# Two transformer layers with self-attention, cross-attention and feed-forward blocks

A Trainium2 kernel in raw Bass, and a series of changes to it. Each change is traced through the code, then its result is given.

The kernel runs its blocks one after another over 8 batches of 512 tokens; each block normalises the tokens, multiplies on the tensor engine and adds a residual. Values are split into a high and a low float32r half, the high half mostly written by the scalar engine and the low half by the vector engine or the pool, so that `product` accumulates three matmuls. In attention, score tiles run `LEAD` tiles ahead: the tensor engine fills `s_bank`, the vector engine takes the row maximum, the scalar engine forms the exponentials, the pool scales them, and the tensor engine transposes them and multiplies by V. The `JOBS` table slips projections and a later batch's layer norm between tiles. An `Events` object counts one kind of step per batch on a semaphore, and its `wait` orders the engines and the sync engine's DMAs.

## The inputs

The reference program's inputs, by name, type and shape:

~~~text
x: float32 [8, 512, 512]
ctx_768: float32 [8, 77, 384]
L0_xattn_ln1_w: float32 [512]
L0_xattn_ln1_b: float32 [512]
L0_xattn_ln2_w: float32 [384]
L0_xattn_ln2_b: float32 [384]
L0_xattn_ln3_w: float32 [512]
L0_xattn_ln3_b: float32 [512]
L0_xattn_Wq: float32 [512, 512]
L0_xattn_Wkv: float32 [384, 1024]
L0_xattn_Wproj: float32 [512, 512]
L0_xattn_bproj: float32 [512]
L0_xattn_W1: float32 [512, 2048]
L0_xattn_b1: float32 [2048]
L0_xattn_W2: float32 [2048, 512]
L0_xattn_b2: float32 [512]
L1_xattn_ln1_g: float32 [512]
L1_xattn_ln1_b: float32 [512]
L1_xattn_ln2_g: float32 [512]
L1_xattn_ln2_b: float32 [512]
L1_xattn_ln3_g: float32 [512]
L1_xattn_ln3_b: float32 [512]
L1_xattn_sa_wq: float32 [512, 512]
L1_xattn_sa_bq: float32 [512]
L1_xattn_sa_wk: float32 [512, 512]
L1_xattn_sa_bk: float32 [512]
L1_xattn_sa_wv: float32 [512, 512]
L1_xattn_sa_bv: float32 [512]
L1_xattn_sa_wo: float32 [512, 512]
L1_xattn_sa_bo: float32 [512]
L1_xattn_ca_wq: float32 [512, 512]
L1_xattn_ca_bq: float32 [512]
L1_xattn_ca_wk: float32 [512, 384]
L1_xattn_ca_bk: float32 [512]
L1_xattn_ca_wv: float32 [512, 384]
L1_xattn_ca_bv: float32 [512]
L1_xattn_ca_wo: float32 [512, 512]
L1_xattn_ca_bo: float32 [512]
L1_xattn_mlp_w1: float32 [2048, 512]
L1_xattn_mlp_b1: float32 [2048]
L1_xattn_mlp_w2: float32 [512, 2048]
L1_xattn_mlp_b2: float32 [512]
~~~

## The kernel

This version passes the check below. Parts that the changes do not touch are left out, as marked.

~~~python
from contextlib import ExitStack
import numpy as np
import concourse.bass as bass
from concourse import mybir
F32 = mybir.dt.float32
F32R = mybir.dt.float32r
ACT = mybir.ActivationFunctionType
ALU = mybir.AluOpType
AX = mybir.AxisListType
P = 128
B, S, D = 8, 512, 512
L, CTX = 77, 384
H, HD = 16, 32
HID = 4 * D
KT = D // P
CT = CTX // P
TT = S // P
G = H // 4
JT = HID // P
GL = 4 * L
SCALE = HD ** -0.5
EPS = 1e-5
S_BANKS = 3
COLS = [("L0_ln1_w", D), ("L0_ln1_b", D), ("L0_ln2_w", CTX), ("L0_ln2_b", CTX), ("L0_ln3_w", D), ("L0_ln3_b", D),
        ("L0_b1", HID), ("L1_ln1_g", D), ("L1_ln1_b", D), ("L1_ln2_g", D), ("L1_ln2_b", D), ("L1_ln3_g", D),
        ("L1_ln3_b", D), ("L1_sa_bq", D), ("L1_sa_bk", D), ("L1_sa_bv", D), ("L1_ca_bq", D), ("L1_ca_bk", D),
        ("L1_ca_bv", D), ("L1_mlp_b1", HID)]
COL_AT, NCOL = {}, 0
for _name, _n in COLS:
    COL_AT[_name] = (NCOL, _n // P)
    NCOL += _n // P
def s_before(s):
    return s - S_BANKS if s >= S_BANKS else (-1, -3, -2)[s]
class Events:
    def __init__(self, sem, per, unit=1):
        self.sem, self.per, self.unit = sem, per, unit
    def wait(self, eng, b, k, alone=None):
        v = b * (self.per * self.unit) + (k + 1) * self.unit
        if isinstance(v, int):
            if v > 0:
                eng.wait_ge(self.sem, v)
            return
        eng.wait_ge(self.sem, v)
        if alone is not None:
            eng.sem_inc(alone, 1)
    def up(self, instruction):
        instruction.then_inc(self.sem, self.unit)
class Names:
    pass
class Phase:
# ... lines 51 to 57 left out
    def sb(self, name, shape, dt=F32):
        return self.ctx.enter_context(self.nc.sbuf_tensor(f"{self.name}_{name}", shape, dt))
    def banks(self, name, n):
        return [self.ctx.enter_context(self.nc.psum_tensor(f"{self.name}_{name}{i}", [P, 512], F32)) for i in range(n)]
    def events(self, name, per=1, unit=1):
        self.sems.append(self.nc.alloc_semaphore(f"{self.name}_{name}"))
        return Events(self.sems[-1], per, unit)
# ... lines 65 to 70 left out
def pairs(eng, pro, body):
# ... lines 72 to 77 left out
    for par in range(2):
        body(B - 2 + par, par, par == 1)
def exists(b):
    return not isinstance(b, int) or 0 <= b < B
def static(b, value):
    return isinstance(b, int) and b == value
def f32(ap):
    return ap.bitcast(F32)
def flat(ap):
    return ap.rearrange("p a n -> p (a n)")
def product(nc, out, wh, wl, xh, xl, first, last):
    nc.tensor.matmul(out, wh, xh, start=first, stop=False)
    nc.tensor.matmul(out, wl, xh, start=False, stop=False)
    return nc.tensor.matmul(out, wh, xl, start=False, stop=last)
def add_hi(nc, hi, bank, bias):
    if bias is None:
        return nc.scalar.activation(hi, bank, ACT.Copy)
    return nc.scalar.activation(hi, bank, ACT.Identity, bias=bias)
def add_lo(nc, lo, hi, bank, bias):
    if bias is None:
        return nc.vector.tensor_tensor(lo, bank, f32(hi), ALU.subtract)
    return nc.vector.scalar_tensor_tensor(lo, bank, bias, f32(hi), ALU.add, ALU.subtract)
def diagonal(ap):
    return bass.AP(ap.tensor, ap.offset, [list(ap.ap[0]), [P + HD, 4], [1, HD]])
def weight_staging(ph, slots, parts=1):
# ... lines 103 to 109 left out
    return wt
def add_matrix(wt, w, hi, lo, scale=1.0, rows=2):
    v = w.rearrange("(c p) n -> p c n", p=P)
    for c in range(0, v.shape[1], rows):
        wt.chunks.append(([v[:, c:c + rows, :]], flat(hi[:, c:c + rows, :]), flat(lo[:, c:c + rows, :]), scale))
def load_weights(sp, wt, first, end):
    for i in range(first, end):
        wt.lo.wait(sp, i - wt.ns, 0)
        at = 0
        for source in wt.chunks[i][0]:
# ... lines 120 to 165 left out
def token_tiles(x):
    return x.rearrange("(b t p) d -> b t p d", b=B, p=P)
# ... lines 168 to 173 left out
def ln_eps(nc, x):
    return nc.gpsimd.tensor_scalar(x.ve[:, :], x.mv[:, :, 1], EPS, 1.0, ALU.add, ALU.mult)
# ... lines 176 to 196 left out
def feed_forward(nc, name, cst, x_in, x_out, ln_w, ln_b, w1, b1, w2, b2_row):
    with ExitStack() as ctx:
# ... lines 199 to 216 left out
        FIRST = 4
        block = ctx.enter_context(nc.Block())
        @block.sync
        def _(sp):
            def pro():
                for t in range(TT):
                    x.full[t].up(sp.dma_start(x.xs[:, t, :], x_old[0, t]))
                load_weights(sp, wt, 0, FIRST)
                x.bias_in.up(sp.dma_start(x.bias[:, :], b2_row.partition_broadcast(P)))
            def body(b, par, last):
                if not last:
                    if static(b, 0):
                        x.e_tr.wait(sp, 0, KT - 1)
                    for t in range(TT):
                        x.stored[t].wait(sp, b - 1, 0, ph.passed)
                        x.full[t].up(sp.dma_start(x.xs[:, t, :], x_old[b + 1, t]))
                if static(b, 0):
                    load_weights(sp, wt, FIRST, JT)
                x.e_tr.wait(sp, b if last else b + 1, KT - 1, ph.passed)
                for t in range(TT):
                    x.full[t].up(sp.dma_start(x.xs[:, t, :], x_old[b, t]))
                for t in range(TT):
                    x.e_res.wait(sp, b, t, ph.passed)
                    x.stored[t].up(sp.dma_start(x_new[b, t], x.xs[:, t, :]))
            pairs(sp, pro, body)
            for t in range(TT):
                x.stored[t].wait(sp, B - 1, 0)
# ... lines 244 to 288 left out
        def _(act):
            def gelu(b, j):
                e_f1.wait(act, b, j)
                e_gl.wait(act, b, j - 2)
                e_g.up(nc.scalar.activation(gf[:, j % 2, :], f1_bank[j % 2][:, :], ACT.Gelu, bias=b1[:, j:j + 1]))
                e_g.wait(act, b, j)
                if j == 0:
                    e_f2.wait(act, b, -1)
                elif j == 1:
                    e_acc.wait(act, b, -1)
                else:
                    e_f2.wait(act, b, j - 2)
                e_gh.up(nc.scalar.activation(gh[:, j % 2, :], gf[:, j % 2, :], ACT.Copy))
            def weights_hi(i):
                wt.full[i % wt.ns].wait(act, i // wt.ns, 0)
                wt.hi.up(weight_hi(nc, wt, i))
            def whole(n, c):
                x.e_tr.wait(act, n, c)
                x.e_hl.wait(act, n, c - x.temps)
                x.e_hf.up(ln_whole(nc, x, T_bank[c % 2], c))
            def pro():
                cst.wait_cols(act)
                weights_hi(0)
                for c in range(KT):
                    whole(0, c)
                weights_hi(1)
                gelu(0, 0)
            def body(b, par, last):
                for j in range(1, JT):
                    if static(b, 0) and j + 1 < JT:
                        weights_hi(j + 1)
                    gelu(b, j)
                    if 8 <= j < 12 and not last:
                        whole(b + 1, j - 8)
                if not last:
                    gelu(b + 1, 0)
            pairs(act, pro, body)
# ... lines 326 to 333 left out
            def stat(n, t):
                x.full[t].wait(dve, n, 0 if static(n, 0) else -1)
                x.e_st.up(ln_stats(nc, x, t))
            def aggregate(n):
                for t in range(TT):
                    x.e_st.wait(dve, n, t, ph.passed)
                    x.e_mv.up(ln_mean(nc, x, t))
            def normalise(n):
                x.e_rs.wait(dve, n, 0)
                for t in range(TT):
                    x.e_xn.up(ln_normalise(nc, x, t))
# ... lines 345 to 380 left out
        def _(pool):
            def layer_norm(n, par):
                x.e_mv.wait(pool, n, TT - 1, ph.passed)
                x.e_ve.up(ln_eps(nc, x))
                x.e_power.wait(pool, 0, 0)
                x.e_ve.wait(pool, n, 0)
                x.e_rs.up(ln_rsqrt(nc, x))
                for c in range(KT):
                    x.e_hh.wait(pool, n, c)
                    x.e_hl.up(ln_lo(nc, x, c, par))
            def pro():
                x.e_power.up(ln_power(nc, x))
                layer_norm(0, 0)
            def body(b, par, last):
                if not last:
                    layer_norm(b + 1, 1 - par)
                if static(b, 0):
                    x.bias_in.wait(pool, 0, 0)
                for t in range(TT):
                    x.full[t].wait(pool, b, 1 if last else 2)
                    x.e_xb.up(add_bias(nc, x, t))
            pairs(pool, pro, body)
def self_attention(nc, name, cst, x_in, x_out, ln_w, ln_b, wq, bq, wk, bk, wv, bv, wo, bo_row):
    with ExitStack() as ctx:
        ph = Phase(nc, ctx, name)
        W = {n: (ph.sb(f"{n}h", [P, KT, D], F32R), ph.sb(f"{n}l", [P, KT, D], F32R)) for n in ("wq", "wk", "wv", "wo")}
# ... lines 407 to 420 left out
        QK_CHUNKS, V_CHUNKS, CHUNKS = 4, 6, 8
        TILES = H * TT
        pj, s_bank, t_bank, o_bank = ph.banks("pj", 2), ph.banks("s", 3), ph.banks("t", 2), ph.banks("o", 1)[0]
        e_zero = ph.events("v_zero", 2)
        e_bqs = ph.events("bqs_set")
        e_v = ph.events("v", TT)
        e_vh, e_vl = ph.events("vh", TT), ph.events("vl", TT)
        e_vb = ph.events("vb", 2 * H)
        e_qk = ph.events("qk", 2 * G)
        e_qkh, e_qkl = ph.events("qkh", 2 * G), ph.events("qkl", 2 * G)
        e_stack = ph.events("stack", 2 * G, 16 * 8)
        e_s = ph.events("s", TILES)
        e_mx = ph.events("mx", TILES)
        e_ex = ph.events("ex", TILES)
        e_ri = ph.events("ri", TILES)
        e_pn = ph.events("pn", TILES)
        e_tp = ph.events("tp", TILES)
        e_ph, e_pl = ph.events("ph", TILES), ph.events("pl", TILES)
        e_pv = ph.events("pv", TILES)
        e_oh, e_ol = ph.events("oh", G), ph.events("ol", G)
        e_out = ph.events("out", TT)
        LEAD, LAG = 6, 2
        JOBS = {2: ("qk", 0, 1, 0), 4: ("qk", 0, 1, 1),
                7: ("O", -1, 0), 9: ("O", -1, 1), 12: ("O", -1, 2), 14: ("O", -1, 3),
                18: ("qk", 0, 2, 0), 21: ("qk", 0, 2, 1), 29: ("qk", 0, 3, 0), 34: ("qk", 0, 3, 1),
                36: ("T", 1, 0), 38: ("T", 1, 1), 40: ("T", 1, 2), 42: ("T", 1, 3),
                44: ("qk", 1, 0, 0), 46: ("qk", 1, 0, 1),
                51: ("V", 1, 0), 53: ("V", 1, 1), 56: ("V", 1, 2), 58: ("V", 1, 3)}
        def jobs(b, v, actions):
            if v in JOBS:
                kind, ahead, *which = JOBS[v]
                if exists(b + ahead):
                    actions[kind](b + ahead, *which)
        def tile(b, s):
            return (b, s) if s < TILES else (b + 1, s - TILES)
        block = ctx.enter_context(nc.Block())
        @block.sync
        def _(sp):
            def stacks(b, g):
                for i, n in enumerate("qk"):
                    e_qkl.wait(sp, b, 2 * g + i, ph.passed)
                    e_s.wait(sp, b, 4 * (g - 1) * TT - 1, ph.passed)
                    for j in range(4):
                        src = f32(parts[n][32 * j:32 * j + 32, :, :])
                        for half in range(2):
                            rows = src if n == "k" else src[:, half:half + 1, :].broadcast_to([HD, 2, S])
                            sp.dma_start(f32(stack[n][64 * half:64 * half + 64, g % 2, j, :]), rows)\
                              .then_inc(e_stack.sem, 16)
            def store(b):
                for t in range(TT):
                    x.e_res.wait(sp, b, t, ph.passed)
                    x.stored[t].up(sp.dma_start(x_new[b, t], x.xs[:, t, :]))
            def pro():
                for t in range(TT):
                    x.full[t].up(sp.dma_start(x.xs[:, t, :], x_old[0, t]))
                load_weights(sp, wt, 0, CHUNKS)
                x.bias_in.up(sp.dma_start(x.bias[:, :], bo_row.partition_broadcast(P)))
                stacks(0, 0)
            def body(b, last):
                stacks(b, 1)
                if static(b, 0):
                    x.e_tr.wait(sp, 0, KT - 1)
                else:
                    store(b - 1)
                if not last:
                    for t in range(TT):
                        x.stored[t].wait(sp, b - 1, 0, ph.passed)
                        x.full[t].up(sp.dma_start(x.xs[:, t, :], x_old[b + 1, t]))
                stacks(b, 2)
                stacks(b, 3)
                if last:
                    for t in range(TT):
                        x.stored[t].wait(sp, b - 1, 0)
                        x.full[t].up(sp.dma_start(x.xs[:, t, :], x_old[b, t]))
                    store(b)
                else:
                    x.e_tr.wait(sp, b + 1, KT - 1, ph.passed)
                    for t in range(TT):
                        x.full[t].up(sp.dma_start(x.xs[:, t, :], x_old[b, t]))
                    stacks(b + 1, 0)
            run(sp, pro, body)
            for t in range(TT):
                x.stored[t].wait(sp, B - 1, 0)
        @block.tensor
        def _(pe):
            def T(n, c):
# ... lines 507 to 511 left out
                x.e_tr.up(ln_transpose(nc, x, pj[c % 2], c, cst.ident[:, :]))
            def qk(b, g, i):
                if g == 0:
                    x.e_hl.wait(pe, b, KT - 1)
                elif g == 1:
                    e_vl.wait(pe, b, 2 + i)
# ... lines 518 to 527 left out
            def V(b, t):
                if static(b, 0):
                    wt.lo.wait(pe, V_CHUNKS - 1, 0)
                if t < 2:
                    e_qkl.wait(pe, b, t)
# ... lines 533 to 538 left out
                                   wl[:, c, :], c == 0, c == KT - 1)
                e_v.up(last)
            def scores(b, s):
                h, qt = s // TT, s % TT
                g, j = h // 4, h % 4
                if qt == 0 and j == 0:
                    e_stack.wait(pe, b, 2 * g + 1)
                e_ex.wait(pe, b, s_before(s))
                e_s.up(nc.tensor.matmul(s_bank[s % S_BANKS][:, :], stack["q"][:, g % 2, j, qt * P:(qt + 1) * P],
                                        stack["k"][:, g % 2, j, :], start=True, stop=True))
            def P_transposed(b, v):
                h, pair, kp = v // 4, v // 2 % 2, v % 2
                if kp == 0:
                    e_pn.wait(pe, b, v + 1)
                e_pl.wait(pe, b, v - 2)
                for k in range(2):
                    for q in range(2):
                        kt, qt = 2 * kp + k, 2 * pair + q
                        last = nc.tensor.transpose(t_bank[v % 2][:, (2 * k + q) * P:(2 * k + q + 1) * P],
                                                   Pr[:, h % 2, qt, kt * P:(kt + 1) * P], cst.ident[:, :])
                e_tp.up(last)
            def PV(b, v):
                h, pair, kp = v // 4, v // 2 % 2, v % 2
                g, j = h // 4, h % 4
                if v % 4 == 0:
                    e_vb.wait(pe, b, 2 * h + 1)
                if v % 16 == 0:
                    e_ol.wait(pe, b, g - 1)
                e_pl.wait(pe, b, v)
                for k in range(2):
                    kt, cols = 2 * kp + k, slice(2 * k * P, 2 * (k + 1) * P)
                    last = product(nc, o_bank[:, 2 * pair * P:2 * (pair + 1) * P], Vbh[:, kt, j, :], Vbl[:, kt, j, :],
                                   PTh[:, v % 2, cols], PTl[:, v % 2, cols], v % 16 == 0 and k == 0,
                                   v % 16 == 15 and k == 1)
                e_pv.up(last)
            def O(b, t, last=False):
                if t == 0:
                    e_ol.wait(pe, b, G - 1)
                if t >= 2:
                    x.e_res.wait(pe, b, t - 2)
# ... lines 579 to 588 left out
            def pro():
                cst.wait_ident(pe)
                for c in range(KT):
                    T(0, c)
                wt.lo.wait(pe, QK_CHUNKS - 1, 0)
                for i in range(2):
                    qk(0, 0, i)
                for t in range(TT):
                    V(0, t)
                for s in range(LEAD):
                    scores(0, s)
                wt.lo.wait(pe, CHUNKS - 1, 0)
            def body(b, last):
                for v in range(TILES):
# ... lines 603 to 606 left out
                    if v >= LAG:
                        PV(b, v - LAG)
                    elif not static(b, 0):
                        PV(b - 1, v - LAG + TILES)
                if last:
                    for v in range(TILES - LAG, TILES):
                        PV(b, v)
                    for t in range(TT):
                        O(b, t, last=True)
            run(pe, pro, body)
        @block.scalar
        def _(act):
            def qk_hi(b, g, i):
                e_qk.wait(act, b, 2 * g + i)
                e_stack.wait(act, b, 2 * (g - 1) + i)
                e_qkh.up(add_hi(nc, parts["qk"[i]][:, 0, :], pj[i][:, :], (bqs if i == 0 else bk)[:, g:g + 1]))
            def v_hi(b, t):
                e_v.wait(act, b, t)
                e_vb.wait(act, b, -1)
                e_vh.up(add_hi(nc, Vh[:, t, :], pj[t % 2][:, :], None))
            def exp(b, s):
# ... lines 628 to 632 left out
            def p_hi(b, v):
                e_tp.wait(act, b, v)
                e_pv.wait(act, b, v - 2)
                e_ph.up(add_hi(nc, PTh[:, v % 2, :], t_bank[v % 2][:, :], None))
            def o_hi(b, g):
                e_pv.wait(act, b, (4 * g + 4) * TT - 1)
                e_out.wait(act, b, -1)
                e_oh.up(add_hi(nc, oTh[:, g, :], o_bank[:, :], bv[:, g:g + 1]))
            def whole(n, c):
                x.e_tr.wait(act, n, c)
                x.e_hl.wait(act, n, c - x.temps)
                x.e_hf.up(ln_whole(nc, x, pj[c % 2], c))
            def weights_hi(first, end):
                for i in range(first, end):
                    wt.full[i % wt.ns].wait(act, i // wt.ns, 0)
                    wt.hi.up(weight_hi(nc, wt, i))
            def pro():
# ... lines 650 to 675 left out
        def _(dve):
# ... lines 677 to 688 left out
            def inverse(b, s):
                h, qt = s // TT, s % TT
                e_ex.wait(dve, b, s)
                e_ri.up(nc.vector.reciprocal(rinv[:, h % 2, qt:qt + 1], rsum[:, h % 2, qt:qt + 1]))
            def p_lo(b, v):
                e_ph.wait(dve, b, v)
                e_pl.up(add_lo(nc, PTl[:, v % 2, :], PTh[:, v % 2, :], t_bank[v % 2][:, :], None))
            def o_lo(b, g):
                e_oh.wait(dve, b, g)
                e_ol.up(add_lo(nc, oTl[:, g, :], oTh[:, g, :], o_bank[:, :], bv[:, g:g + 1]))
            def stat(n, t):
                x.full[t].wait(dve, n, 0 if static(n, 0) else -1)
                x.e_st.up(ln_stats(nc, x, t))
            def aggregate(n):
                for t in range(TT):
                    x.e_st.wait(dve, n, t, ph.passed)
                    x.e_mv.up(ln_mean(nc, x, t))
            def normalise(n, t):
                x.e_rs.wait(dve, n, 0)
                x.e_xn.up(ln_normalise(nc, x, t))
# ... lines 709 to 740 left out
            def body(b, last):
                for v in range(TILES):
# ... lines 743 to 747 left out
                    if not (last and v + LEAD >= TILES):
                        maximum(*tile(b, v + LEAD))
                    p_lo(b, v)
                    if not (last and v + LEAD - 1 >= TILES):
                        inverse(*tile(b, v + LEAD - 1))
                    if not last:
                        if 22 <= v < 26:
                            stat(b + 1, v - 22)
                        if v == 26:
                            aggregate(b + 1)
                        if 28 <= v < 32:
                            normalise(b + 1, v - 28)
                if last:
                    o_lo(b, G - 1)
                    for t in range(TT):
                        add_output(b, t)
            run(dve, pro, body)
        @block.gpsimd
        def _(pool):
            def normal(b, s):
                h, qt = s // TT, s % TT
                e_ri.wait(pool, b, s, ph.passed)
                p = Pr[:, h % 2, qt, :]
                e_pn.up(nc.gpsimd.tensor_scalar(p, p, rinv[:, h % 2, qt:qt + 1], 0.0, ALU.mult, ALU.add))
            def place_v(b, h):
                j = h % 4
                e_pv.wait(pool, b, (h - 4) * TT + TT - 1, ph.passed)
                if h == 0:
                    e_vl.wait(pool, b, TT - 1, ph.passed)
                for dst, src in ((Vbh, Vh), (Vbl, Vl)):
                    e_vb.up(nc.gpsimd.tensor_copy(dst[:, :, j, HD * j:HD * (j + 1)],
                                                  f32(src[:, :, HD * h:HD * (h + 1)])))
            def pro():
                x.e_power.up(ln_power(nc, x))
                x.e_mv.wait(pool, 0, TT - 1)
                x.e_ve.up(ln_eps(nc, x))
                x.e_power.wait(pool, 0, 0)
                x.e_ve.wait(pool, 0, 0)
                x.e_rs.up(ln_rsqrt(nc, x))
                for z in (Vbh, Vbl):
                    e_zero.up(nc.gpsimd.memset(f32(z[:, :, :, :]), 0.0))
                for c in range(KT):
                    x.e_hh.wait(pool, 0, c)
                    x.e_hl.up(ln_lo(nc, x, c))
                x.bias_in.wait(pool, 0, 0)
                e_zero.wait(pool, 0, 1)
                for h in range(3):
                    place_v(0, h)
                for s in range(LEAD - 1):
                    normal(0, s)
            def body(b, last):
                for v in range(TILES):
                    if v % 4 == 2 and v // 4 + 3 < H:
                        place_v(b, v // 4 + 3)
                    if not (last and v + LEAD - 1 >= TILES):
                        normal(*tile(b, v + LEAD - 1))
                    if not last:
                        if v == 26:
                            x.e_mv.wait(pool, b + 1, TT - 1, ph.passed)
                            x.e_ve.up(ln_eps(nc, x))
                            x.e_ve.wait(pool, b + 1, 0)
                            x.e_rs.up(ln_rsqrt(nc, x))
                        if JOBS.get(v, "-")[0] == "T":
                            x.e_hh.wait(pool, b + 1, JOBS[v][2])
                            x.e_hl.up(ln_lo(nc, x, JOBS[v][2]))
                        if v >= TILES - 3:
                            place_v(b + 1, v - (TILES - 3))
                    if v in (48, 50, 52, 54):
                        x.full[(v - 48) // 2].wait(pool, b, 1 if last else 2)
                        x.e_xb.up(add_bias(nc, x, (v - 48) // 2))
            run(pool, pro, body)
def context_kv(nc, name, cst, ctx_in, ln, wk, bk, wv, Kh, Kl, V, later):
    with ExitStack() as ctx:
        ph = Phase(nc, ctx, name)
        N = B * L
# ... lines 823 to 825 left out
        W = [(ph.sb(f"w{n}h", [P, CT, D], F32R), ph.sb(f"w{n}l", [P, CT, D], F32R)) for n in "kv"]
# ... lines 827 to 844 left out
        NT, NK = len(tiles), len(keys)
        block = ctx.enter_context(nc.Block())
        @block.sync
        def _(sp):
            e_x.up(sp.dma_start(x[:, :, :], ctx_in.rearrange("b l d -> l b d")))
            load_weights(sp, wt, 0, 2)
            load_weights(sp, later, 0, len(later.chunks))
        @block.vector
        def _(dve):
            cst.wait_cols(dve)
            e_x.wait(dve, 0, 0)
            if ln:
                for b in range(B):
                    e_st.up(nc.vector.bn_stats(stats[:, b, :], x[:, b, :]))
                for b in range(B):
                    e_st.wait(dve, b, 0)
                    e_mv.up(nc.vector.bn_aggr(mv[:, b, :], stats[:, b, :]))
                e_rs.wait(dve, 0, 0)
                for b in range(B):
                    e_xn.up(nc.vector.tensor_scalar(x[:, b, :], x[:, b, :], mv[:, b, 0:1], rs[:, b, :],
                                                    ALU.subtract, ALU.mult))
            wt.hi.wait(dve, 0, 0)
            wt.lo.up(weight_lo(nc, wt, 0))
            for u, (half, c) in enumerate(tiles):
                lo, hi = cTl[:, c, half * GL:(half + 1) * GL], cTh[:, c, half * GL:(half + 1) * GL]
                if ln:
                    e_t.wait(dve, u, 0)
                    e_hl.wait(dve, u - 2, 0)
                    e_hf.up(nc.vector.tensor_scalar(tmp[:, u % 2, :], banks[u][:, 0:GL], ln[0][:, c:c + 1],
                                                    ln[1][:, c:c + 1], ALU.mult, ALU.add))
                    e_hh.wait(dve, u, 0)
                    e_hl.up(nc.vector.tensor_tensor(lo, tmp[:, u % 2, :], f32(hi), ALU.subtract))
                else:
                    e_hh.wait(dve, u, 0)
                    e_hl.up(nc.vector.tensor_tensor(lo, banks[u][:, 0:GL], f32(hi), ALU.subtract))
            wt.hi.wait(dve, 1, 0)
            wt.lo.up(weight_lo(nc, wt, 1))
            for u, (g, half) in enumerate(keys):
                e_kh.wait(dve, u, 0)
                cols = slice(half * GL, (half + 1) * GL)
                e_kc.up(add_lo(nc, Kl[:, g, cols], Kh[:, g, cols], banks[(NT + u) % 8][:, 0:GL],
                               None if bk is None else bk[:, g:g + 1]))
                if u % 2:
                    later.hi.wait(dve, u // 2, 0)
                    later.lo.up(weight_lo(nc, later, u // 2))
        @block.gpsimd
        def _(pool):
            if ln:
                e_pw.up(nc.gpsimd.memset(power[:, :, :], -0.5))
                e_mv.wait(pool, B - 1, 0)
                e_ve.up(nc.gpsimd.tensor_scalar(ve[:, :, 0], mv[:, :, 1], EPS, 1.0, ALU.add, ALU.mult))
                e_ve.wait(pool, 0, 0)
                e_pw.wait(pool, 0, 0)
                e_rs.up(nc.gpsimd.tensor_tensor(rs[:, :, 0], ve[:, :, 0], power[:, :, 0], ALU.pow))
        @block.scalar
        def _(act):
            cst.wait_cols(act)
            wt.full[0].wait(act, 0, 0)
            wt.hi.up(weight_hi(nc, wt, 0))
            for u, (half, c) in enumerate(tiles):
                hi = cTh[:, c, half * GL:(half + 1) * GL]
                if ln:
                    e_hf.wait(act, u, 0)
                    e_hh.up(nc.scalar.activation(hi, tmp[:, u % 2, :], ACT.Copy))
                else:
                    e_t.wait(act, u, 0)
                    e_hh.up(nc.scalar.activation(hi, banks[u][:, 0:GL], ACT.Copy))
            wt.full[1].wait(act, 0, 0)
            wt.hi.up(weight_hi(nc, wt, 1))
            for u, (g, half) in enumerate(keys):
                e_k.wait(act, u, 0)
                e_kh.up(add_hi(nc, Kh[:, g, half * GL:(half + 1) * GL], banks[(NT + u) % 8][:, 0:GL],
                               None if bk is None else bk[:, g:g + 1]))
                if u % 2:
                    i = u // 2
                    later.full[i % later.ns].wait(act, i // later.ns, 0)
                    later.hi.up(weight_hi(nc, later, i))
            for b in range(B):
                e_v.wait(act, b, 0)
                e_vc.up(nc.scalar.activation(V[:, b, :], banks[(NT + NK + b) % 8][0:L, :], ACT.Copy))
        @block.tensor
        def _(pe):
            cst.wait_ident(pe)
            e_x.wait(pe, 0, 0)
            if ln:
                e_xn.wait(pe, B - 1, 0)
            for u, (half, c) in enumerate(tiles):
                for i in range(4):
                    last = nc.tensor.transpose(banks[u][:, i * L:(i + 1) * L], x[:, half * 4 + i, c * P:(c + 1) * P],
                                               cst.ident[0:L, 0:L])
                e_t.up(last)
            e_hl.wait(pe, NT - 1, 0)
            wt.lo.wait(pe, 1, 0)
            for u, (g, half) in enumerate(keys):
                gs, hs = slice(g * P, (g + 1) * P), slice(half * GL, (half + 1) * GL)
                for c in range(CT):
                    last = product(nc, banks[(NT + u) % 8][:, 0:GL], W[0][0][:, c, gs], W[0][1][:, c, gs],
                                   cTh[:, c, hs], cTl[:, c, hs], c == 0, c == CT - 1)
                e_k.up(last)
            for b in range(B):
                e_kc.wait(pe, b, 0)
                ls = slice(b * L, (b + 1) * L)
                for c in range(CT):
                    last = product(nc, banks[(NT + NK + b) % 8][0:L, :], cTh[:, c, ls], cTl[:, c, ls],
                                   W[1][0][:, c, :], W[1][1][:, c, :], c == 0, c == CT - 1)
                e_v.up(last)
def cross_attention(nc, name, cst, x_in, x_out, ctx_in, ln_w, ln_b, ctx_ln, wq, bq, wk, bk, wv, bv, wo, bo_row):
    with ExitStack() as ctx:
# ... lines 953 to 955 left out
        W = {n: (ph.sb(f"{n}h", [P, KT, D], F32R), ph.sb(f"{n}l", [P, KT, D], F32R)) for n in ("wq", "wo")}
# ... lines 957 to 966 left out
        nmax, rsum, rinv = (ph.sb(n, [P, G, TT, 4]) for n in ("nmax", "rsum", "rinv"))
        bqs = ph.sb("bqs", [P, KT])
        oTh, oTl = ph.sb("oTh", [P, G, S], F32R), ph.sb("oTl", [P, G, S], F32R)
        x = token_buffers(ph, ln_w, ln_b, residual=stage[:, :, :].rearrange("p a (b d) -> p (a b) d", b=2))
        x_old, x_new = token_tiles(x_in), token_tiles(x_out)
        TILES = G * TT
        pj, s_bank, t_bank, o_bank = ph.banks("pj", 2), ph.banks("s", 3), ph.banks("t", 2), ph.banks("o", 1)[0]
        xr_full = [ph.events(f"xr_full{t}", 1, 16) for t in range(TT)]
        e_zero = ph.events("zero", 4)
        e_bqs = ph.events("bqs_set")
        e_kb = ph.events("kb", 1, 16 * 8)
        e_vb = ph.events("vb", 8)
        e_q = ph.events("q", G)
# ... lines 980 to 984 left out
        e_pn = ph.events("pn", TILES)
        e_tp = ph.events("tp", H)
        e_ph, e_pl = ph.events("ph", H), ph.events("pl", H)
        e_pv = ph.events("pv", H)
        e_oh, e_ol = ph.events("oh", G), ph.events("ol", G)
        e_out = ph.events("out", TT)
        LEAD, LAG = 8, 2
        JOBS = {1: ("Q", 1, 0), 2: ("Q", 1, 1), 3: ("O", -1, 0), 4: ("O", -1, 1), 5: ("O", -1, 2), 6: ("O", -1, 3),
                8: ("Q", 1, 2), 10: ("Q", 1, 3), 11: ("T", 2, 0), 12: ("T", 2, 1), 13: ("T", 2, 2), 14: ("T", 2, 3)}
        def jobs(b, v, actions):
            if v in JOBS:
                kind, ahead, which = JOBS[v]
                if exists(b + ahead) and kind in actions:
                    actions[kind](b + ahead, which)
        def tile(b, s):
            return (b, s) if s < TILES else (b + 1, s - TILES)
        def has_tile(last, s):
            return s < TILES or not last
        block = ctx.enter_context(nc.Block())
        @block.sync
        def _(sp):
            def load(n, t):
                x.full[t].up(sp.dma_start(x.xs[:, t, :], x_old[n, t]))
            def load_again(b):
                for t in range(TT):
                    x.stored[t].wait(sp, b - 1, 0, ph.passed)
                    xr_full[t].up(sp.dma_start(x.xr[:, t, :], x_old[b, t]))
            def place_k(n, par):
                e_s.wait(sp, n - 2, TILES - 1, ph.passed)
                e_kb.wait(sp, n - 1, 0, ph.passed)
                for dst, src in ((Kbh, Kh), (Kbl, Kl)):
                    for j in range(4):
                        rows = slice(HD * j, HD * (j + 1))
                        sp.dma_start(f32(dst[rows, par, :, j, :]), f32(src[rows, :, bass.ds(n * L, L)]))\
                          .then_inc(e_kb.sem, 16)
            def store(b):
                for t in range(TT):
                    x.e_res.wait(sp, b, t, ph.passed)
                    x.stored[t].up(sp.dma_start(x_new[b, t], x.xr[:, t, :]))
            def pro():
                for t in range(TT):
                    load(0, t)
                x.bias_in.up(sp.dma_start(x.bias[:, :], bo_row.partition_broadcast(P)))
                e_zero.wait(sp, 0, 3)
                place_k(0, 0)
                x.e_tr.wait(sp, 0, KT - 1)
                for t in range(TT):
                    load(1, t)
                load_again(0)
                place_k(1, 1)
            def body(b, par, last):
                if exists(b + 2):
                    x.e_tr.wait(sp, b + 1, KT - 1, ph.passed)
                    for t in range(TT):
                        load(b + 2, t)
                if not static(b, 0):
                    store(b - 1)
                    load_again(b)
                if exists(b + 2):
                    place_k(b + 2, par)
            pairs(sp, pro, body)
            store(B - 1)
            for t in range(TT):
                x.stored[t].wait(sp, B - 1, 0)
        @block.tensor
        def _(pe):
# ... lines 1051 to 1057 left out
            def Q(n, g):
                if g < 2:
                    x.e_hl.wait(pe, n, KT - 1)
                elif static(n, 0) or static(n, 1):
                    e_ql.wait(pe, n, g - 2)
# ... lines 1063 to 1070 left out
            def scores(b, par, s):
                g, qt = s // TT, s % TT
                if qt == 0:
                    e_ql.wait(pe, b, g)
                if s == 0:
                    e_kb.wait(pe, b, 0)
                e_ex.wait(pe, b, s_before(s))
                qs = slice(qt * P, (qt + 1) * P)
                kh, kl = (k[:, par, g, :, :].rearrange("p j l -> p (j l)") for k in (Kbh, Kbl))
                e_s.up(product(nc, s_bank[s % S_BANKS][:, 0:GL], qTh[:, g, qs], qTl[:, g, qs], kh, kl, True, True))
            def P_transposed(b, h):
                g, j = h // 4, h % 4
                if j == 0:
                    e_pn.wait(pe, b, g * TT + TT - 1)
                e_pl.wait(pe, b, h - 2)
                for qt in range(TT):
                    last = nc.tensor.transpose(t_bank[j % 2][0:L, qt * P:(qt + 1) * P],
                                               Pr[:, g, qt, j * L:(j + 1) * L], cst.ident[:, :])
                e_tp.up(last)
            def PV(b, h):
                g, j = h // 4, h % 4
                if j == 0:
                    e_ol.wait(pe, b, g - 1)
                    e_vb.wait(pe, b, 2 * g + 1)
                e_pl.wait(pe, b, h)
                e_pv.up(product(nc, o_bank[:, :], Vbh[0:L, g, j, :], Vbl[0:L, g, j, :], PTh[:, j % 2, :],
                                PTl[:, j % 2, :], j == 0, j == 3))
            def O(b, t):
                if t == 0:
                    e_ol.wait(pe, b, G - 1)
                if t >= 2:
                    x.e_res.wait(pe, b, t - 2)
# ... lines 1103 to 1141 left out
        def _(act):
# ... lines 1143 to 1154 left out
            def p_hi(b, h):
                e_tp.wait(act, b, h)
                e_pv.wait(act, b, h - 2)
                e_ph.up(add_hi(nc, PTh[:, h % 2, :], t_bank[h % 2][0:L, :], None))
            def o_hi(b, g):
                e_pv.wait(act, b, 4 * g + 3)
                e_out.wait(act, b, -1)
                e_oh.up(add_hi(nc, oTh[:, g, :], o_bank[:, :], None if bv is None else bv[:, g:g + 1]))
            def whole(n, c):
                x.e_tr.wait(act, n, c)
                x.e_hl.wait(act, n, c - x.temps)
                x.e_hf.up(ln_whole(nc, x, pj[c % 2], c))
            def pro():
                for c in range(KT):
# ... lines 1169 to 1191 left out
        def _(dve):
# ... lines 1193 to 1199 left out
            def inverse(b, s):
                e_ex.wait(dve, b, s)
                e_ri.up(nc.vector.reciprocal(rinv[:, s // TT, s % TT, :], rsum[:, s // TT, s % TT, :]))
            def p_lo(b, h):
                e_ph.wait(dve, b, h)
                e_pl.up(add_lo(nc, PTl[:, h % 2, :], PTh[:, h % 2, :], t_bank[h % 2][0:L, :], None))
            def o_lo(b, g):
                e_oh.wait(dve, b, g)
                e_ol.up(add_lo(nc, oTl[:, g, :], oTh[:, g, :], o_bank[:, :], None if bv is None else bv[:, g:g + 1]))
            def stat(n, t):
                x.full[t].wait(dve, n, 0)
                x.e_st.up(ln_stats(nc, x, t))
            def aggregate(n):
                for t in range(TT):
                    x.e_st.wait(dve, n, t, ph.passed)
                    x.e_mv.up(ln_mean(nc, x, t))
            def normalise(n, t):
                x.e_rs.wait(dve, n, 0)
                x.e_xn.up(ln_normalise(nc, x, t))
# ... lines 1219 to 1272 left out
        def _(pool):
            def place_v(n, g, before):
                src = Vall[:, n, P * g:P * (g + 1)].rearrange("p (j d) -> p j d", j=4)
                if before:
                    e_pn.wait(pool, *before, ph.passed)
                e_pv.wait(pool, n - 1, 4 * g + 3, ph.passed)
                e_vb.up(nc.gpsimd.tensor_copy(diagonal(Vbh[0:L, g, :, :]), src))
                e_vb.wait(pool, n, 2 * g, ph.passed)
                e_vb.up(nc.gpsimd.tensor_tensor(diagonal(Vbl[0:L, g, :, :]), src, f32(diagonal(Vbh[0:L, g, :, :])),
                                                ALU.subtract))
                e_vb.wait(pool, n, 2 * g + 1, ph.passed)
            def normal(b, s):
                e_ri.wait(pool, b, s, ph.passed)
                p = Pr[:, s // TT, s % TT, :].rearrange("p (j l) -> p j l", j=4)
                e_pn.up(nc.gpsimd.tensor_tensor(p, p, rinv[:, s // TT, s % TT, :].unsqueeze(2).broadcast_to([P, 4, L]),
                                                ALU.mult))
            def rsqrt(n):
                x.e_mv.wait(pool, n, TT - 1, ph.passed)
                x.e_ve.up(ln_eps(nc, x))
                x.e_ve.wait(pool, n, 0)
                x.e_rs.up(ln_rsqrt(nc, x))
            def lo(n, c):
                x.e_hh.wait(pool, n, c)
                x.e_hl.up(ln_lo(nc, x, c))
# ... lines 1297 to 1335 left out
class Constants:
    def __init__(self, nc, ctx, cols):
        self.nc = nc
        self.ident = ctx.enter_context(nc.sbuf_tensor("ident", [P, P], F32))
        self.cols = ctx.enter_context(nc.sbuf_tensor("cols", [P, NCOL], F32))
        self.s_ident, self.s_cols = (ctx.enter_context(nc.semaphore(n)) for n in ("s_ident", "s_cols"))
        with nc.Block() as block:
            @block.gpsimd
            def _(pool):
                nc.gpsimd.memset(self.ident[:, :], 0.0).then_inc(self.s_ident, 1)
                pool.wait_ge(self.s_ident, 1)
                nc.gpsimd.affine_select(out=self.ident[:, :], in_=self.ident[:, :], compare_op=ALU.not_equal, fill=1.0,
                                        base=0, pattern=[[-1, P]], channel_multiplier=1).then_inc(self.s_ident, 1)
            @block.sync
            def _(sp):
                sp.dma_start(self.cols[:, :], cols).then_inc(self.s_cols, 16)
# ... lines 1352 to 1358 left out
def program(nc, a, out):
    with ExitStack() as ctx:
        cst = Constants(nc, ctx, a["cols"])
        c = cst.col
        x = [a["x"]] + [nc.dram_tensor(f"x_{i}", (B * S, D), F32).ap() for i in range(1, 5)] + [out]
# ... lines 1364 to 1375 left out
def kernel(**inputs):
# ... lines 1377 to 1391 left out
    aps = {k: nc.dram_tensor(f"in_{k}", w.shape, mybir.dt.from_np(w.dtype), kind="ExternalInput").ap()
           for k, w in arrays.items()}
    out = nc.dram_tensor("out", (B * S, D), F32, kind="ExternalOutput").ap()
# ... lines 1395 to 1398 left out
~~~

## The check

Each version is built for the chip and then run in the instruction-level simulator with its race detector on. The run must end, and the outputs must be finite and agree with the reference within bounds. A version can fail by a data race (a PSUM bank conflict among them), a semaphore race, a deadlock, NaN or inf, wrong values, a read of memory that it has not written, or a refusal by the build. The simulator fills memory that was never written with NaN and refuses most reads of bytes that still belong to an earlier tile.

## Change 1, to the kernel above

~~~diff
--- before.py
+++ after.py
@@ -751,12 +751,12 @@
                     if not (last and v + LEAD - 1 >= TILES):
                         inverse(*tile(b, v + LEAD - 1))
                     if not last:
-                        if 22 <= v < 26:
-                            stat(b + 1, v - 22)
-                        if v == 26:
+                        if v in (20, 22, 24, 26):
+                            stat(b + 1, (v - 20) // 2)
+                        if v == 27:
                             aggregate(b + 1)
-                        if 28 <= v < 32:
-                            normalise(b + 1, v - 28)
+                        if 29 <= v < 33:
+                            normalise(b + 1, v - 29)
                 if last:
                     o_lo(b, G - 1)
                     for t in range(TT):
@@ -766,9 +766,13 @@
         def _(pool):
             def normal(b, s):
                 h, qt = s // TT, s % TT
-                e_ri.wait(pool, b, s, ph.passed)
+                if s % 2 == 0:
+                    e_ri.wait(pool, b, s // 2, ph.passed)
                 p = Pr[:, h % 2, qt, :]
                 e_pn.up(nc.gpsimd.tensor_scalar(p, p, rinv[:, h % 2, qt:qt + 1], 0.0, ALU.mult, ALU.add))
+            def lo(n, c):
+                x.e_hh.wait(pool, n, c)
+                x.e_hl.up(ln_lo(nc, x, c))
             def place_v(b, h):
                 j = h % 4
                 e_pv.wait(pool, b, (h - 4) * TT + TT - 1, ph.passed)
@@ -793,16 +797,16 @@
                 e_zero.wait(pool, 0, 1)
                 for h in range(3):
                     place_v(0, h)
-                for s in range(LEAD - 1):
+                for s in range(LEAD - 2):
                     normal(0, s)
             def body(b, last):
                 for v in range(TILES):
                     if v % 4 == 2 and v // 4 + 3 < H:
                         place_v(b, v // 4 + 3)
-                    if not (last and v + LEAD - 1 >= TILES):
-                        normal(*tile(b, v + LEAD - 1))
+                    if not (last and v + LEAD - 2 >= TILES):
+                        normal(*tile(b, v + LEAD - 2))
                     if not last:
-                        if v == 26:
+                        if v == 27:
                             x.e_mv.wait(pool, b + 1, TT - 1, ph.passed)
                             x.e_ve.up(ln_eps(nc, x))
                             x.e_ve.wait(pool, b + 1, 0)
~~~

In `self_attention` `normal` waits on `e_ri` only for even tiles, at index `s // 2`, and runs one tile later, while the layer-norm steps move to other iterations. Two things are to be checked: whether the wait on `e_ri` guarantees that `inverse` has written `rinv` for both tiles it covers, and whether `aggregate`, the pool's `ln_rsqrt` and `normalise` still follow one another without a cycle.

`e_ri` keeps `TILES` = 64 events per batch, and `inverse` raises it once per tile, after `e_ex.wait(dve, b, s)`. In `pro` the pool runs `normal(0, s)` for s = 0 to 3. For s = 0 the wait asks for 1; for s = 1 there is no wait; for s = 2 it asks for 2, which is only tile 1's event.

A count of 1 shows that `inverse(0, 0)` ran, and therefore `exp` of tile 0. `normal(0, 1)` then scales `Pr[:, 0, 1, :]` in place by `rinv[:, 0, 1:2]`. The chain from `exp` of tile 1 through `e_ex`, `inverse` and `e_ri` is no longer awaited, so the pool's read of `Pr` is unordered with the scalar engine's write, and its read of `rinv` with the reciprocal.

`aggregate` at 27 follows the last `stat` at 26, the pool awaits `e_mv` at 27, and `normalise` awaits `e_rs` from 29. Reaching `aggregate` needs `p_lo(b, 27)`, hence `normal` of tile 27; the pool has issued tiles through 31 by then. That place has no cycle; the race stands.

Verdict: it fails with a data race.

Result: the version failed with a data race.

~~~text
RaceCondition: Single-core race (core 0)
READ(L1sa_Pr) without proper synchronization with prior op WRITE(L1sa_Pr) which is Activation instruction #1088, but this READ is only synchronized with Activation instructions through #1087.
Prior Instruction I-15274 : ACT Activation wait:S[L1sa_mx]>=2 out=[dt.float32@L1sa_Pr_set+512:[[4096, 128], [1, 512]], dt.float32@L1sa_rsum_set+1:[[8, 128], [1, 1]]] in=[dt.float32@L1sa_s1_set:[[512, 128], [1, 512]], dt.float32@L1sa_nmax_set+1:[[8, 128], [1, 1]], 1, 0] func=ActivationFunctionType.Exp  update:S[L1sa_ex]++1
[cut]
~~~

## Change 2, to the kernel above

This one passes the check and is taken as given; a later change starts from it.

~~~diff
--- before.py
+++ after.py
@@ -29,8 +29,6 @@
 for _name, _n in COLS:
     COL_AT[_name] = (NCOL, _n // P)
     NCOL += _n // P
-def s_before(s):
-    return s - S_BANKS if s >= S_BANKS else (-1, -3, -2)[s]
 class Events:
     def __init__(self, sem, per, unit=1):
         self.sem, self.per, self.unit = sem, per, unit
@@ -439,7 +437,9 @@
         e_pv = ph.events("pv", TILES)
         e_oh, e_ol = ph.events("oh", G), ph.events("ol", G)
         e_out = ph.events("out", TT)
-        LEAD, LAG = 6, 2
+        LEAD, LAG, S_BANKS = 6, 2, 3
+        def s_before(s):
+            return s - S_BANKS if s >= S_BANKS else (-1, -3, -2)[s]
         JOBS = {2: ("qk", 0, 1, 0), 4: ("qk", 0, 1, 1),
                 7: ("O", -1, 0), 9: ("O", -1, 1), 12: ("O", -1, 2), 14: ("O", -1, 3),
                 18: ("qk", 0, 2, 0), 21: ("qk", 0, 2, 1), 29: ("qk", 0, 3, 0), 34: ("qk", 0, 3, 1),
@@ -970,7 +970,7 @@
         x = token_buffers(ph, ln_w, ln_b, residual=stage[:, :, :].rearrange("p a (b d) -> p (a b) d", b=2))
         x_old, x_new = token_tiles(x_in), token_tiles(x_out)
         TILES = G * TT
-        pj, s_bank, t_bank, o_bank = ph.banks("pj", 2), ph.banks("s", 3), ph.banks("t", 2), ph.banks("o", 1)[0]
+        pj, s_bank, t_bank, o_bank = ph.banks("pj", 2), ph.banks("s", 2), ph.banks("t", 2), ph.banks("o", 2)
         xr_full = [ph.events(f"xr_full{t}", 1, 16) for t in range(TT)]
         e_zero = ph.events("zero", 4)
         e_bqs = ph.events("bqs_set")
@@ -988,7 +988,7 @@
         e_pv = ph.events("pv", H)
         e_oh, e_ol = ph.events("oh", G), ph.events("ol", G)
         e_out = ph.events("out", TT)
-        LEAD, LAG = 8, 2
+        LEAD, LAG, S_BANKS = 8, 2, 2
         JOBS = {1: ("Q", 1, 0), 2: ("Q", 1, 1), 3: ("O", -1, 0), 4: ("O", -1, 1), 5: ("O", -1, 2), 6: ("O", -1, 3),
                 8: ("Q", 1, 2), 10: ("Q", 1, 3), 11: ("T", 2, 0), 12: ("T", 2, 1), 13: ("T", 2, 2), 14: ("T", 2, 3)}
         def jobs(b, v, actions):
@@ -1074,7 +1074,7 @@
                     e_ql.wait(pe, b, g)
                 if s == 0:
                     e_kb.wait(pe, b, 0)
-                e_ex.wait(pe, b, s_before(s))
+                e_ex.wait(pe, b, s - S_BANKS)
                 qs = slice(qt * P, (qt + 1) * P)
                 kh, kl = (k[:, par, g, :, :].rearrange("p j l -> p (j l)") for k in (Kbh, Kbl))
                 e_s.up(product(nc, s_bank[s % S_BANKS][:, 0:GL], qTh[:, g, qs], qTl[:, g, qs], kh, kl, True, True))
@@ -1090,10 +1090,10 @@
             def PV(b, h):
                 g, j = h // 4, h % 4
                 if j == 0:
-                    e_ol.wait(pe, b, g - 1)
+                    e_ol.wait(pe, b, g - 2)
                     e_vb.wait(pe, b, 2 * g + 1)
                 e_pl.wait(pe, b, h)
-                e_pv.up(product(nc, o_bank[:, :], Vbh[0:L, g, j, :], Vbl[0:L, g, j, :], PTh[:, j % 2, :],
+                e_pv.up(product(nc, o_bank[g % 2][:, :], Vbh[0:L, g, j, :], Vbl[0:L, g, j, :], PTh[:, j % 2, :],
                                 PTl[:, j % 2, :], j == 0, j == 3))
             def O(b, t):
                 if t == 0:
@@ -1159,7 +1159,7 @@
             def o_hi(b, g):
                 e_pv.wait(act, b, 4 * g + 3)
                 e_out.wait(act, b, -1)
-                e_oh.up(add_hi(nc, oTh[:, g, :], o_bank[:, :], None if bv is None else bv[:, g:g + 1]))
+                e_oh.up(add_hi(nc, oTh[:, g, :], o_bank[g % 2][:, :], None if bv is None else bv[:, g:g + 1]))
             def whole(n, c):
                 x.e_tr.wait(act, n, c)
                 x.e_hl.wait(act, n, c - x.temps)
@@ -1205,7 +1205,7 @@
                 e_pl.up(add_lo(nc, PTl[:, h % 2, :], PTh[:, h % 2, :], t_bank[h % 2][0:L, :], None))
             def o_lo(b, g):
                 e_oh.wait(dve, b, g)
-                e_ol.up(add_lo(nc, oTl[:, g, :], oTh[:, g, :], o_bank[:, :], None if bv is None else bv[:, g:g + 1]))
+                e_ol.up(add_lo(nc, oTl[:, g, :], oTh[:, g, :], o_bank[g % 2][:, :], None if bv is None else bv[:, g:g + 1]))
             def stat(n, t):
                 x.full[t].wait(dve, n, 0)
                 x.e_st.up(ln_stats(nc, x, t))
~~~

## Change 3, on top of change 2

~~~diff
--- before.py
+++ after.py
@@ -20,7 +20,6 @@
 GL = 4 * L
 SCALE = HD ** -0.5
 EPS = 1e-5
-S_BANKS = 3
 COLS = [("L0_ln1_w", D), ("L0_ln1_b", D), ("L0_ln2_w", CTX), ("L0_ln2_b", CTX), ("L0_ln3_w", D), ("L0_ln3_b", D),
         ("L0_b1", HID), ("L1_ln1_g", D), ("L1_ln1_b", D), ("L1_ln2_g", D), ("L1_ln2_b", D), ("L1_ln3_g", D),
         ("L1_ln3_b", D), ("L1_sa_bq", D), ("L1_sa_bk", D), ("L1_sa_bv", D), ("L1_ca_bq", D), ("L1_ca_bk", D),
@@ -442,10 +441,10 @@
             return s - S_BANKS if s >= S_BANKS else (-1, -3, -2)[s]
         JOBS = {2: ("qk", 0, 1, 0), 4: ("qk", 0, 1, 1),
                 7: ("O", -1, 0), 9: ("O", -1, 1), 12: ("O", -1, 2), 14: ("O", -1, 3),
-                18: ("qk", 0, 2, 0), 21: ("qk", 0, 2, 1), 29: ("qk", 0, 3, 0), 34: ("qk", 0, 3, 1),
-                36: ("T", 1, 0), 38: ("T", 1, 1), 40: ("T", 1, 2), 42: ("T", 1, 3),
-                44: ("qk", 1, 0, 0), 46: ("qk", 1, 0, 1),
-                51: ("V", 1, 0), 53: ("V", 1, 1), 56: ("V", 1, 2), 58: ("V", 1, 3)}
+                18: ("qk", 0, 2, 0), 20: ("qk", 0, 2, 1), 27: ("qk", 0, 3, 0), 34: ("qk", 0, 3, 1),
+                35: ("T", 1, 0), 37: ("T", 1, 1), 39: ("T", 1, 2), 41: ("T", 1, 3),
+                45: ("qk", 1, 0, 0), 47: ("qk", 1, 0, 1),
+                50: ("V", 1, 0), 53: ("V", 1, 1), 56: ("V", 1, 2), 58: ("V", 1, 3)}
         def jobs(b, v, actions):
             if v in JOBS:
                 kind, ahead, *which = JOBS[v]
@@ -560,11 +559,8 @@
             def PV(b, v):
                 h, pair, kp = v // 4, v // 2 % 2, v % 2
                 g, j = h // 4, h % 4
-                if v % 4 == 0:
-                    e_vb.wait(pe, b, 2 * h + 1)
                 if v % 16 == 0:
                     e_ol.wait(pe, b, g - 1)
-                e_pl.wait(pe, b, v)
                 for k in range(2):
                     kt, cols = 2 * kp + k, slice(2 * k * P, 2 * (k + 1) * P)
                     last = product(nc, o_bank[:, 2 * pair * P:2 * (pair + 1) * P], Vbh[:, kt, j, :], Vbl[:, kt, j, :],
@@ -610,6 +606,7 @@
                         PV(b - 1, v - LAG + TILES)
                 if last:
                     for v in range(TILES - LAG, TILES):
+                        e_pl.wait(pe, b, v)
                         PV(b, v)
                     for t in range(TT):
                         O(b, t, last=True)
@@ -751,12 +748,12 @@
                     if not (last and v + LEAD - 1 >= TILES):
                         inverse(*tile(b, v + LEAD - 1))
                     if not last:
-                        if 22 <= v < 26:
-                            stat(b + 1, v - 22)
-                        if v == 26:
+                        if 20 <= v < 24:
+                            stat(b + 1, v - 20)
+                        if v == 24:
                             aggregate(b + 1)
-                        if 28 <= v < 32:
-                            normalise(b + 1, v - 28)
+                        if 26 <= v < 30:
+                            normalise(b + 1, v - 26)
                 if last:
                     o_lo(b, G - 1)
                     for t in range(TT):
@@ -802,7 +799,7 @@
                     if not (last and v + LEAD - 1 >= TILES):
                         normal(*tile(b, v + LEAD - 1))
                     if not last:
-                        if v == 26:
+                        if v == 24:
                             x.e_mv.wait(pool, b + 1, TT - 1, ph.passed)
                             x.e_ve.up(ln_eps(nc, x))
                             x.e_ve.wait(pool, b + 1, 0)
~~~

`PV` in `self_attention` drops its waits on `e_vb` and `e_pl`, the latter kept only for the final tiles, and several jobs and layer-norm steps move. Two things are to be checked: whether the waits in `P_transposed` order each `PV` after the `place_v` and `p_lo` it reads, and whether the moved `JOBS`, `stat`, `aggregate` and `normalise` leave no cycle of waits.

Iteration v ends with `PV(b, v - LAG)`, behind `P_transposed(b, v)`, whose `e_pl.wait(pe, b, v - 2)` names the same tile's `p_lo`. At v = 0 and 1 the indices −2 and −1 are tiles 62 and 63 of the previous batch; the last batch awaits them explicitly. `PV(b, 4h)` runs in iteration 4h + 2, behind `e_pn` at index 4h + 3. The pool issues `place_v` of head h before that `normal`; the closest case is `place_v(b + 1, 0)` at v = 61 against `normal(b + 1, 3)` at 62. The Trainium skill's GPSIMD page has each core finish its share before the next instruction and completion need all eight, so both of `PV`'s inputs are ordered.

The `JOBS` entries keep their sequence. `stat` at 20 to 23 follows the last `O` at 14. The pool's `e_mv` wait at 24 comes after `normal(b, 29)`, and `inverse` of tile 29 precedes `aggregate`; `normalise` at 26 to 29 precedes `T` at 35. Group 3's `qk` at 27 follows `scores` of tile 32 at 26, which awaited both group-2 stacks. The `v_hi` that follows `V` at 50 awaits `place_v(b, 15)`, which the pool issues first in iteration 50, behind `PV(b, 47)` of iteration 49. None of these waits reaches a later iteration.

Verdict: it passes the check.

Result: the version passed the check.

## Change 4, on top of change 3

~~~diff
--- before.py
+++ after.py
@@ -425,7 +425,7 @@
         e_vb = ph.events("vb", 2 * H)
         e_qk = ph.events("qk", 2 * G)
         e_qkh, e_qkl = ph.events("qkh", 2 * G), ph.events("qkl", 2 * G)
-        e_stack = ph.events("stack", 2 * G, 16 * 8)
+        e_stack = {n: ph.events(f"stack_{n}", G, 16 * 8) for n in "qk"}
         e_s = ph.events("s", TILES)
         e_mx = ph.events("mx", TILES)
         e_ex = ph.events("ex", TILES)
@@ -464,7 +464,7 @@
                         for half in range(2):
                             rows = src if n == "k" else src[:, half:half + 1, :].broadcast_to([HD, 2, S])
                             sp.dma_start(f32(stack[n][64 * half:64 * half + 64, g % 2, j, :]), rows)\
-                              .then_inc(e_stack.sem, 16)
+                              .then_inc(e_stack[n].sem, 16)
             def store(b):
                 for t in range(TT):
                     x.e_res.wait(sp, b, t, ph.passed)
@@ -541,7 +541,8 @@
                 h, qt = s // TT, s % TT
                 g, j = h // 4, h % 4
                 if qt == 0 and j == 0:
-                    e_stack.wait(pe, b, 2 * g + 1)
+                    for n in "qk":
+                        e_stack[n].wait(pe, b, g)
                 e_ex.wait(pe, b, s_before(s))
                 e_s.up(nc.tensor.matmul(s_bank[s % S_BANKS][:, :], stack["q"][:, g % 2, j, qt * P:(qt + 1) * P],
                                         stack["k"][:, g % 2, j, :], start=True, stop=True))
@@ -615,7 +616,7 @@
         def _(act):
             def qk_hi(b, g, i):
                 e_qk.wait(act, b, 2 * g + i)
-                e_stack.wait(act, b, 2 * (g - 1) + i)
+                e_stack["qk"[i]].wait(act, b, g - 1)
                 e_qkh.up(add_hi(nc, parts["qk"[i]][:, 0, :], pj[i][:, :], (bqs if i == 0 else bk)[:, g:g + 1]))
             def v_hi(b, t):
                 e_v.wait(act, b, t)
~~~

The single semaphore `e_stack` in `self_attention` becomes two, one for the `q` copies and one for the `k` copies, each with `G` events per batch. Two things are to be checked: whether `qk_hi` at index `g - 1` overwrites `parts[n]` only after all eight DMAs of the previous group have read it, and whether `scores` waits for both stacks of group `g`.

For each part n, `stacks` issues 4 × 2 = 8 DMAs that add 16 each to `e_stack[n].sem`, so one group is one event of 128 and a batch has `G` = 4. `e_stack["qk"[i]].wait(act, b, g - 1)` asks for (4b + g) · 128, all copies of that part through group g − 1; for g = 0 that ends with the previous batch's group 3. `stacks(b, g)` stands behind `e_qkl.wait(sp, b, 2 * g + i, ph.passed)`, and the low half subtracts what `qk_hi` writes. No DMA of that part in group g is therefore in flight during the wait. The Trainium skill's DMA page takes the full increment as proof that the data landed, so `parts[n]` has been read by all eight.

At `qt == 0 and j == 0`, `scores` awaits (4b + g + 1) · 128 on both semaphores. A DMA of group g + 1 follows `qk_hi(b, g + 1, i)`, which itself awaited (4b + g + 1) · 128 on that part's semaphore. A later copy cannot stand in for a missing one, and the matmul reads two complete stacks.

Verdict: it passes the check.

Result: the version passed the check.

## Change 5, on top of change 3

~~~diff
--- before.py
+++ after.py
@@ -425,7 +425,7 @@
         e_vb = ph.events("vb", 2 * H)
         e_qk = ph.events("qk", 2 * G)
         e_qkh, e_qkl = ph.events("qkh", 2 * G), ph.events("qkl", 2 * G)
-        e_stack = ph.events("stack", 2 * G, 16 * 8)
+        e_stack = {n: ph.events(f"stack_{n}", G, 16 * 8) for n in "qk"}
         e_s = ph.events("s", TILES)
         e_mx = ph.events("mx", TILES)
         e_ex = ph.events("ex", TILES)
@@ -464,7 +464,7 @@
                         for half in range(2):
                             rows = src if n == "k" else src[:, half:half + 1, :].broadcast_to([HD, 2, S])
                             sp.dma_start(f32(stack[n][64 * half:64 * half + 64, g % 2, j, :]), rows)\
-                              .then_inc(e_stack.sem, 16)
+                              .then_inc(e_stack[n].sem, 16)
             def store(b):
                 for t in range(TT):
                     x.e_res.wait(sp, b, t, ph.passed)
@@ -541,7 +541,8 @@
                 h, qt = s // TT, s % TT
                 g, j = h // 4, h % 4
                 if qt == 0 and j == 0:
-                    e_stack.wait(pe, b, 2 * g + 1)
+                    for n in "qk":
+                        e_stack[n].wait(pe, b, g)
                 e_ex.wait(pe, b, s_before(s))
                 e_s.up(nc.tensor.matmul(s_bank[s % S_BANKS][:, :], stack["q"][:, g % 2, j, qt * P:(qt + 1) * P],
                                         stack["k"][:, g % 2, j, :], start=True, stop=True))
@@ -615,7 +616,7 @@
         def _(act):
             def qk_hi(b, g, i):
                 e_qk.wait(act, b, 2 * g + i)
-                e_stack.wait(act, b, 2 * (g - 1) + i)
+                e_stack["qk"[i]].wait(act, b, g - 1)
                 e_qkh.up(add_hi(nc, parts["qk"[i]][:, 0, :], pj[i][:, :], (bqs if i == 0 else bk)[:, g:g + 1]))
             def v_hi(b, t):
                 e_v.wait(act, b, t)
@@ -748,12 +749,12 @@
                     if not (last and v + LEAD - 1 >= TILES):
                         inverse(*tile(b, v + LEAD - 1))
                     if not last:
-                        if 20 <= v < 24:
-                            stat(b + 1, v - 20)
-                        if v == 24:
+                        if 22 <= v < 26:
+                            stat(b + 1, v - 22)
+                        if v == 26:
                             aggregate(b + 1)
-                        if 26 <= v < 30:
-                            normalise(b + 1, v - 26)
+                        if 28 <= v < 32:
+                            normalise(b + 1, v - 28)
                 if last:
                     o_lo(b, G - 1)
                     for t in range(TT):
@@ -799,7 +800,7 @@
                     if not (last and v + LEAD - 1 >= TILES):
                         normal(*tile(b, v + LEAD - 1))
                     if not last:
-                        if v == 24:
+                        if v == 26:
                             x.e_mv.wait(pool, b + 1, TT - 1, ph.passed)
                             x.e_ve.up(ln_eps(nc, x))
                             x.e_ve.wait(pool, b + 1, 0)
~~~

`e_stack` in `self_attention` is split into one semaphore for `q` and one for `k`, and `stat`, `aggregate`, `normalise` and the pool's `ln_eps` step move two iterations later. Two things are to be checked: whether the per-stack counts awaited by `qk_hi` and `scores` cover the DMAs they depend on, and whether `normalise` completes for the `T` jobs from 35 on without a cycle of waits.

Each call of `stacks` gives `q` and `k` 8 DMAs of 16, which is 128 on the part's own semaphore. `qk_hi` awaits (4b + g) · 128 before it rewrites `parts["qk"[i]]`. The copies of group g wait on `e_qkl`, whose low half is computed from this very `qk_hi`, so at that moment no more than (4b + g) · 128 has been issued. Only all of it landing meets the count, as the Trainium skill's DMA page requires. `scores` awaits (4b + g + 1) · 128 on both; group g + 1 of a part is issued only behind a `qk_hi` that awaited that count. Both waits cover their DMAs.

On the vector engine `stat` runs at 22 to 25, `aggregate` at 26 and `normalise` at 28 to 31. At 26 the pool issues `normal` of tile 31, whose `inverse` stands before `aggregate` in the same iteration, and then awaits `e_mv`. `p_lo(b, 31)` needs `P_transposed(b, 31)`, whose pair needs `normal` of tile 31, already issued. `normalise` thus needs tensor iterations only through 31, and the first `T` is at 35, so no wait turns back on itself.

Verdict: it passes the check.

Result: the version passed the check.
